# A change to a kernel

A Trainium2 kernel in Tile. Each change is traced through the code before it is run; then its result is given, and at the end why.

## The inputs

From the reference program:

~~~python
kernel_name = 'mk_seq_postln_d1_jaxref_r4_4c2e28'
~~~

The reference program's inputs, by name, type and shape:

~~~text
L0_attn_X: float32 [4, 2048, 256]
L0_attn_Wq: float32 [256, 256]
L0_attn_bq: float32 [256]
L0_attn_Wk: float32 [256, 256]
L0_attn_bk: float32 [256]
L0_attn_Wv: float32 [256, 256]
L0_attn_bv: float32 [256]
L0_ffn_router_w: float32 [256, 16]
L0_ffn_router_bias: float32 [16]
L0_ffn_expert_gate_w: float32 [15, 256, 128]
L0_ffn_expert_up_w: float32 [15, 256, 128]
L0_ffn_expert_down_w: float32 [15, 128, 256]
L0_ffn_conv_w: float32 [128, 256, 3]
L0_ffn_shared_up_w: float32 [256, 128]
L0_ffn_shared_down_w: float32 [128, 256]
~~~

## The kernel

This version passes the check below. Parts that the changes do not touch are left out, as marked.

~~~python
from contextlib import ExitStack
import concourse.bass as bass
import concourse.tile as tile
from concourse import mybir
from concourse.bass import ds
from concourse.masks import make_identity
from concourse._compat import with_exitstack
F32 = mybir.dt.float32
I32 = mybir.dt.int32
U32 = mybir.dt.uint32
AF = mybir.ActivationFunctionType
ALU = mybir.AluOpType
AX = mybir.AxisListType
PSUM = bass.MemoryType.PSUM
DRAM = bass.MemoryType.DRAM
P = 128
B, L, D = 4, 2048, 256
H, HD = 16, 16
BLK = 32
NB = L // BLK
NSEL = 256
NT = B * L
E, NI = 16, 128
TB = 512
NCHUNK = NT // TB
BIG = 1e30
GONE = -3e38
def bcast(ap, n):
    return ap.unsqueeze(len(ap.shape)).to_broadcast([*ap.shape, n])
def rep(ap, n):
    return ap.unsqueeze(1).to_broadcast([ap.shape[0], n, *ap.shape[1:]])
def constants(nc, pool):
# ... lines 33 to 43 stand in the diff
        t = pool.tile([P, 1], I32, tag=f"{name}_i", name=f"{name}_i")
        nc.vector.tensor_scalar(
            t, pi, shift, mask, op0=ALU.logical_shift_right, op1=ALU.bitwise_and
        )
# ... lines 48 to 51 left out
    j64 = bits("j64", 5, 3, 64)
# ... lines 53 to 55 left out
    base = pool.tile([P, 1], F32, tag="base", name="base")
    nc.vector.tensor_tensor(base, b1024, hh4, op=ALU.add)
    nc.vector.tensor_tensor(base, base, j1, op=ALU.add)
    modd = bits("modd", 4, 1, 2.0**-12)
    meven = pool.tile([P, 1], F32, tag="meven", name="meven")
    nc.vector.tensor_scalar(meven, modd, -1.0, 2.0**-12, op0=ALU.mult, op1=ALU.add)
    iota = pool.tile([P, 256], F32, tag="iota", name="iota")
    nc.gpsimd.iota(
        iota, pattern=[[1, 256]], base=0, channel_multiplier=0,
        allow_small_or_imprecise_dtypes=True,
    )
    eps = pool.tile([P, 1], F32, tag="eps", name="eps")
# ... lines 68 to 95 left out
    for a in range(2):
        half = slice(64 * a, 64 * a + 64)
        nc.vector.tensor_copy(
            pick[:, half].rearrange("p (e y x) -> p e y x", x=4, y=8),
            ident.rearrange("p (x a y e) -> p a e y x", x=4, a=2, y=8)[:, a],
        )
        nc.vector.tensor_copy(
            turn.rearrange("p (x a y e) -> p a e y x", x=4, a=2, y=8)[:, a],
# ... lines 104 to 119 stand in the diff
    ident = c["ident"]
    with ExitStack() as st:
        wp = st.enter_context(tc.tile_pool(name="a_w", bufs=1))
        p2 = st.enter_context(tc.tile_pool(name="a_2", bufs=3))
# ... lines 124 to 127 left out
        for i, (w, b) in enumerate(weights):
            wn = wp.tile([P, 2, D], F32, tag=f"wn{i}", name=f"wn{i}")
            nc.scalar.dma_start(out=wn, in_=w.rearrange("(o p) f -> p o f", p=P))
            bt = wp.tile([P, 2], F32, tag=f"bt{i}", name=f"bt{i}")
# ... lines 132 to 142 left out
        for ch in range(NCHUNK):
# ... lines 144 to 155 left out
            for i in range(3):
                for oc in range(2):
# ... lines 158 to 174 left out
                    eng = nc.sync if oc == 0 else nc.scalar
                    eng.dma_start(
                        out=tables[i][ds(ch * 16, 16), ds(oc * P, P), :].rearrange(
                            "n f q -> f n q"
                        ),
                        in_=pj.rearrange("p (n q) -> p n q", q=BLK),
                    )
def select_any(tc, c, sums, nd, keep):
    nc = tc.nc
    ident, iota = c["ident"], c["iota"]
    qsum, ksum, vsum = sums
    with ExitStack() as st:
        p1 = st.enter_context(tc.tile_pool(name="b_1", bufs=1))
# ... lines 188 to 193 stand in the diff
                band_i[half * 64 : half * 64 + 64, :],
                pattern=[[-1, NB]],
                base=0,
                channel_multiplier=1,
# ... lines 198 to 203 left out
        for par, m in enumerate((c["meven"], c["modd"])):
# ... lines 205 to 231 left out
        for b in range(B):
            for oc in range(2):
                for par in range(2):
                    eng = nc.sync if par == 0 else nc.scalar
# ... lines 236 to 245 left out
        at = p1.tile([P, NSEL], U32, tag="at", name="at")
# ... lines 247 to 263 left out
        blk = p1.tile([P, 2, NSEL], F32, tag="blk", name="blk")
# ... lines 265 to 275 left out
        nc.vector.tensor_scalar(
            code[:, 0:2, :], blk, 16.0, c["base"], op0=ALU.mult, op1=ALU.add
        )
        nc.vector.tensor_scalar(code[:, 2, :], qb, c["j64"], None, op0=ALU.add)
# ... lines 280 to 285 left out
            codeT.rearrange("p a t r -> p (a t r)"), code.rearrange("p a s -> p (a s)")
        )
        nc.vector.tensor_copy(keep["rows"], codeT[:, 0:2, :, :])
        nc.vector.tensor_copy(keep["code_f"], codeT[:, 3, :, :])
# ... lines 290 to 296 stand in the diff
        )
        nc.vector.tensor_copy(keep["code_s"], pc[:, 0:256].rearrange("p (t r) -> p t r", r=32))
        pth = psl.tile([P, 512], F32, tag="pl", name="pth")
        nc.tensor.transpose(pth[:, 0:P], top[:, NSEL // 8 - 1, 7:8].to_broadcast([P, P]), ident)
# ... lines 301 to 330 left out
        for g4 in range(8):
# ... lines 332 to 338 left out
            for i in range(4):
                n = 4 * g4 + i
                cc, oc, b = n // 8, (n // 4) % 2, n % 4
# ... lines 342 to 351 left out
def attend_any(tc, c, tables, keep, att):
    nc = tc.nc
    iota = c["iota"]
    rows_of = [t.rearrange("n (h d) q -> (n h) (d q)", d=HD) for t in tables]
    attv = att.rearrange("(b n q) (i j e d) -> b i j e n q d", b=B, n=NB, i=4, j=2, e=2)
    with ExitStack() as st:
        pg = st.enter_context(tc.tile_pool(name="c_g", bufs=3))
        p1 = st.enter_context(tc.tile_pool(name="c_1", bufs=1))
        p2 = st.enter_context(tc.tile_pool(name="c_2", bufs=2))
# ... lines 361 to 421 left out
            s["tiles"].append((sb, vt))
# ... lines 423 to 439 left out
            sb, vt = s["tiles"][tp]
# ... lines 441 to 472 left out
            hot = p1.tile([P, 8, 256], F32, tag="hot", name=f"hot{g}")
# ... lines 474 to 490 left out
            mx = p2.tile([P, 2, 33], F32, tag="mx", name=f"mx{g}")
# ... lines 492 to 558 left out
            s = {"tiles": []}
# ... lines 560 to 572 left out
NOFF = NSEL - NBAND
OT = (4 * NOFF + 31) // 32
# ... lines 575 to 584 left out
def prepare(tc, c, kf, x, weights, dram, nd, keep):
    nc = tc.nc
    ident = c["ident"]
    pe, dve, act, pool, sp = (
        InOrder(tc, e) for e in (nc.tensor, nc.vector, nc.scalar, nc.gpsimd, nc.sync)
    )
    with ExitStack() as st:
        wp = st.enter_context(tc.tile_pool(name="a_w", bufs=1))
        p1 = st.enter_context(tc.tile_pool(name="b_1", bufs=1))
        p2 = st.enter_context(tc.tile_pool(name="a_2", bufs=2))
# ... lines 595 to 598 left out
        pst = st.enter_context(tc.tile_pool(name="b_ps", bufs=1, space=PSUM))
# ... lines 600 to 606 left out
        for ch in range(3):
# ... lines 608 to 693 left out
        for half in range(2):
# ... lines 695 to 705 left out
        sums, qpar = [], []
# ... lines 707 to 711 left out
        off = p1.tile([P, 32, NB], F32, tag="off", name="off")
        lst = p1.tile([P, NB * NB // 2], F32, tag="lst", name="lst")
        R8 = ROUNDS * 8
        NS = OT * 32
# ... lines 716 to 824 left out
            at = p1.tile([P, R8], U32, tag="at", name="at")
# ... lines 826 to 909 left out
            blk = p1.tile([P, 2, NS], F32, tag="blk", name="blk")
# ... lines 911 to 949 left out
            dve.tensor_copy(keep["rows"][:, 0:2], coded[:, 0:2])
# ... lines 951 to 998 left out
        for ch in range(NCHUNK):
# ... lines 1000 to 1023 left out
        for g4 in range(9):
            if g4 < 8:
                lts[g4] = coarse_out(g4)
            ahead(1)
            if g4 > 0:
                coarse_sum(g4 - 1, lts.pop(g4 - 1))
# ... lines 1030 to 1036 stand in the diff
        InOrder(tc, e) for e in (nc.tensor, nc.vector, nc.scalar, nc.gpsimd, nc.sync)
    )
    def matmul(*args, **kw):
        return pe.matmul(*args, start=True, stop=True, **kw)
    rows_of = [dram[n].rearrange("n (h d) q -> (n h) (d q)", d=HD) for n in ("tabq", "tabk", "tabv")]
    NU = L // 256
    NX = L // P + 1
    NX0 = NX // 2 + 1
    GALL = 4 * B
    with ExitStack() as st:
        p1 = st.enter_context(tc.tile_pool(name="c_1", bufs=1))
        p2 = st.enter_context(tc.tile_pool(name="c_2", bufs=2))
        p3 = st.enter_context(tc.tile_pool(name="c_3", bufs=3))
        dp = st.enter_context(tc.tile_pool(name="c_d", bufs=1, space=DRAM))
        ps4 = st.enter_context(tc.tile_pool(name="c_p4", bufs=1, space=PSUM))
        ps2 = st.enter_context(tc.tile_pool(name="c_p2", bufs=1, space=PSUM))
        ps1 = st.enter_context(tc.tile_pool(name="c_p1", bufs=1, space=PSUM))
        NQ = 3
        KW = L + P
        qts, kts = [], []
        for i in range(NQ):
            qts.append(p1.tile([P, L], F32, tag=f"qt{i}", name=f"qt{i}"))
            kts.append(p1.tile([P, KW], F32, tag=f"kt{i}", name=f"kt{i}"))
        scratch = qts[NQ - 1]
        modf, k8, q8, t8 = (scratch[:, 256 * n : 256 * n + 256] for n in range(4))
        pool.iota(
            modf.rearrange("p (n q) -> p n q", q=BLK), pattern=[[1, 8], [0, BLK]], base=0,
            channel_multiplier=0, allow_small_or_imprecise_dtypes=True,
# ... lines 1065 to 1080 left out
        NO = 2
# ... lines 1082 to 1091 left out
        def begin(g):
            groups[g] = {
                "q": qts[g % NQ],
                "k": kts[g % NQ],
                "m": p3.tile([P, 2, 4, 8], F32, tag="m", name=f"m{g}"),
                "ob": p2.tile([P, 16, 4, 17], F32, tag="ob", name=f"ob{g}"),
            }
        def load(g, n):
# ... lines 1100 to 1112 left out
        def load_v(g, n, part):
# ... lines 1114 to 1122 left out
            x0, x1 = w0 + 2 * part, w0 + 2 * part + 2
            if n == 0 and part == 3:
                x1 = NX0
            if x0 == 0:
                pool.memset(v3[0:BLK, 0, :], 0.0)
            if x1 == NX:
                for q in range(1, 4):
                    pool.memset(v3[32 * q : 32 * q + 32, NX - 1 - w0, :], 0.0)
            a, z = max(x0, 1), min(x1, NX - 1)
            sp.dma_start(out=v3[BLK:P, x0 - w0 : z - w0, :], in_=src[0 : P - BLK, x0:z, :])
            sp.dma_start(
                out=v3[0:BLK, a - w0 : x1 - w0, :], in_=src[P - BLK : P, a - 1 : x1 - 1, :]
            )
        def row_max(g, u):
# ... lines 1137 to 1155 stand in the diff
        def lay_max(g, h):
            s = groups[g]
            pt = ps1.tile([P, 512], F32, tag="pt", name=f"pmt{g}_{h}")
            pe.transpose(pt[0:32, 0:P], s["m"][:, h].rearrange("p j w -> p (j w)"), ident)
            mt = p2.tile([32, P], F32, tag="mt", name=f"mt{g}_{h}")
            act.activation(mt, pt[0:32, 0:P], AF.Copy, scale=-1.0)
            for j in range(4):
                row = s["q"][32 * j + KROWS : 32 * j + KROWS + 1, 1024 * h : 1024 * h + 1024]
                sp.dma_start(
                    out=row.rearrange("o (w t) -> o w t", w=8), in_=mt[8 * j : 8 * j + 8, :]
                )
        def scores(g, u):
            s = groups[g]
            pa = ps4.tile([P, 4, 512], F32, tag="pa", name=f"ps{g}_{u}")
# ... lines 1170 to 1218 left out
        tiles = {}
# ... lines 1220 to 1265 left out
                d["pa"] = ps2.tile([P, 2, 8, 2, 32], F32, tag="px", name=f"pS{k}")
# ... lines 1267 to 1349 left out
        def off_scan(g):
            b, i = g // 4, g % 4
            s = groups[g]
            NS = OT * 32
# ... lines 1354 to 1369 left out
        def off_scale(g):
# ... lines 1371 to 1374 left out
            ts = range(OT * i // 4, (OT * i + OT - 1) // 4 + 1)
# ... lines 1376 to 1394 left out
        def off_hot(g, u):
            b, i = g // 4, g % 4
            s = groups[g]
            t0 = OT * i // 4
            if u == 0:
                code = p2.tile([P, 2, 3], F32, tag="codeg", name=f"codeg{g}")
                dve.tensor_scalar(
                    code, keep["code"][:, :, t0 : t0 + 3, b], -256.0 * i, None, op0=ALU.add
                )
                s["code"] = code
                s["hot"] = p1.tile([P, 2, 3, 256], F32, tag="hot", name=f"hot{g}")
                s["off"] = p2.tile([P, 18, 4, 16], F32, tag="oo", name=f"oo{g}")
            dve.tensor_tensor(
                s["hot"][:, u], rep(c["byq"], 3), bcast(s["code"][:, u], 256), op=ALU.is_equal
            )
        def off_sum(g, part):
# ... lines 1411 to 1433 stand in the diff
                dve.tensor_scalar(none, nm, 0.5, -1e9, op0=ALU.is_lt, op1=ALU.mult)
                dve.scalar_tensor_tensor(
                    mx, mx, 0.25, none, op0=ALU.mult, op1=ALU.add
                )
        def store_low(n):
            lv = keep["lw"].rearrange("p (c o b) x -> p b c o x", c=4, o=2)
            for cc in range(4):
                b, o, par = n // 4, n // 2 % 2, n % 2
                dst = dram["low"][b, 2 * o + cc // 2, :, :, 2 * (cc % 2) + par, :]
                sp.dma_start(
                    out=dst.rearrange("c w x -> w c x"),
                    in_=lv[par * 64 : par * 64 + 64, b, cc, o],
# ... lines 1446 to 1496 left out
        def merge_end(g):
# ... lines 1498 to 1501 left out
            for n in range(2):
                half = slice(8 * n, 8 * n + 8)
                sp.dma_start(
                    out=att[b * L : (b + 1) * L, 64 * i : 64 * i + 64].rearrange(
# ... lines 1506 to 1508 left out
                )
        sums = [p1.tile([P, 17, 32], F32, tag=f"o{t}", name=f"o{t}") for t in range(OT)]
        TURN = 2 * NU
        plan = [[] for _ in range(TURN * (GALL + 3))]
# ... lines 1513 to 1522 stand in the diff
        for g in range(GALL + 2):
            z, b, i = TURN * g, g // 4, g % 4
            if g < GALL and i == 0:
                for t in range(OT):
                    k, at = b * OT + t, z + 7 * t
                    put(at, off_scores, k, 0)
                    put(at, fetch, k + NO, 0)
                    put(at + 1, off_v, k)
                    put(at + 1, fetch, k + NO, 1)
                    put(at + 1, off_scores, k, 1)
                    put(at + 2, off_exp, k)
                    put(at + 2, fetch, k + NO, 2)
                    put(at + 3, off_turn, k)
# ... lines 1536 to 1540 left out
                    put(at + 6, off_store, k)
                    put(at + 6, take, k + NO, 1)
            if g < GALL:
                put(z + 11, lay_max, g, 0)
                put(z + TURN + 2, lay_max, g, 1)
                if g + 1 < GALL:
                    for n in range(8):
                        put(z + n + 2, load, g + 1, n)
            if 0 < g <= GALL:
                scan, scale, at = OWN[i]
                put(z + scan, off_pen, g - 1)
                put(z + scan, off_scan, g - 1)
                put(z + scan + 1, off_weights, g - 1)
# ... lines 1554 to 1560 stand in the diff
                        put(z + 2 + 2 * part, load_v, g - 1, 1, part)
            if g < GALL and g % 2 == 0:
                for part in range(4):
                    put(z + 11 + part, load_v, g, 0, part)
            if g > 1:
                put(z + 8, merge_exp, g - 2)
                put(z + 9, merge_weights, g - 2)
                put(z + 11, merge_band, g - 2)
                put(z + 12, merge_end, g - 2)
# ... lines 1570 to 1575 stand in the diff
        for n in range(8):
            load(0, n)
        for k in range(NO):
            blanks(k)
# ... lines 1580 to 1610 left out
def normalise(nc, pool, eps, z, out, name):
# ... lines 1612 to 1617 left out
    nc.scalar.activation(rs, mv[:, :, 1], AF.Sqrt, bias=eps)
    nc.vector.reciprocal(rs, rs)
    for j in range(4):
        nc.vector.tensor_scalar(
            out[:, j, :], z[:, j, :], mv[:, j, 0:1], rs[:, j : j + 1],
# ... lines 1623 to 1629 stand in the diff
MAXT = [(2 * n * TB + NE * (P - 1)) // P for n in SEGS]
TRASH = [n * P for n in MAXT]
def experts(tc, c, x, att, w, xs, out):
    nc = tc.nc
    ident, iota, eps = c["ident"], c["iota"], c["eps"]
    rw, rb, gw, uw, dw, cw, su, sd = w
    pe, dve, act, pool, sp = (
        InOrder(tc, e) for e in (nc.tensor, nc.vector, nc.scalar, nc.gpsimd, nc.sync)
    )
    with ExitStack() as st:
        wp = st.enter_context(tc.tile_pool(name="d_w", bufs=1))
        p1 = st.enter_context(tc.tile_pool(name="d_1", bufs=1))
        dp = st.enter_context(tc.tile_pool(name="d_d", bufs=1, space=DRAM))
        p2 = st.enter_context(tc.tile_pool(name="d_2", bufs=2))
        p3 = st.enter_context(tc.tile_pool(name="d_3", bufs=3))
        p4 = st.enter_context(tc.tile_pool(name="d_4", bufs=4))
        px = st.enter_context(tc.tile_pool(name="d_x", bufs=2))
        pg = st.enter_context(tc.tile_pool(name="d_g", bufs=6))
        ps_m = st.enter_context(tc.tile_pool(name="d_pm", bufs=2, space=PSUM))
        ps_h = st.enter_context(tc.tile_pool(name="d_ph", bufs=2, space=PSUM))
        ps_y = st.enter_context(tc.tile_pool(name="d_py", bufs=2, space=PSUM))
        ys = [dp.tile([TRASH[i], D], F32, tag=f"ys{i}", name=f"ys{i}") for i in range(NSEG)]
        accd = dp.tile([NT, D], F32, tag="accd", name="accd")
        dn = {}
        def load(ch):
            tok = ds(ch * TB, TB)
            d = dn[ch] = {}
            d["x"] = p3.tile([P, 4, D], F32, tag="xt", name=f"dx{ch}")
            sp.dma_start(out=d["x"], in_=x[tok, :].rearrange("(j p) f -> p j f", p=P))
# ... lines 1659 to 1674 stand in the diff
        act.dma_start(out=rbt, in_=rb.unsqueeze(0).to_broadcast([P, E]))
        cwn = wp.tile([P, D, 3], F32, tag="cwn", name="cwn")
        act.dma_start(out=cwn, in_=cw)
        sut = wp.tile([P, 2, NI], F32, tag="sut", name="sut")
        act.dma_start(out=sut, in_=su.rearrange("(k p) i -> p k i", p=P))
        sdt = wp.tile([P, D], F32, tag="sdt", name="sdt")
        act.dma_start(out=sdt, in_=sd)
        load(1)
        ones = wp.tile([P, 512], F32, tag="ones", name="ones")
        dve.memset(ones, 1.0)
        before = wp.tile([P, P], F32, tag="before", name="before")
        pool.memset(before, 1.0)
        pool.affine_select(
            out=before, in_=before, pattern=[[1, P]], compare_op=ALU.is_gt, fill=0.0,
            base=0, channel_multiplier=-1,
        )
        trash = wp.tile([P, 2, max(SEGT)], F32, tag="trash", name="trash")
        pool.iota(
            trash, pattern=[[P, 2], [2 * P, max(SEGT)]], base=0, channel_multiplier=1,
            allow_small_or_imprecise_dtypes=True,
# ... lines 1695 to 1697 left out
        def load_weights(e0):
# ... lines 1699 to 1720 left out
        seg_of = [i for i, n in enumerate(SEGS) for _ in range(n)]
        def begin(i):
            n = SEGT[i]
            def part(pl, tag, dt, k, *dims):
# ... lines 1725 to 1730 left out
            segs.append({
                "x1": part(px, "x1", F32, 1, D).rearrange("p (t f) -> p t f", f=D),
                "hot": part(px, "hot", F32, 2, E).rearrange("p (k e t) -> p k e t", k=2, e=E),
                "cnt": part(px, "cnt", F32, 1, E).rearrange("p (e t) -> p e t", e=E),
                "w": part(p3, "w", F32, 2).rearrange("p (k t) -> p k t", k=2),
                "pos": part(p3, "pos", I32, 2).rearrange("p (k t) -> p k t", k=2),
                "back": part(p3, "back", I32, 2).rearrange("p (k t) -> p k t", k=2),
                "sent": [],
                "of": px.tile([1, max(MAXT)], I32, tag="of", name=f"of{i}"),
            })
        def place_of(ch):
            i = seg_of[ch]
# ... lines 1743 to 1749 stand in the diff
            for j in range(4):
                dve.bn_stats(s[:, j, :], z[:, j, :])
            for j in range(4):
                dve.bn_aggr(mv[:, j, :], s[:, j, :])
            rs = p3.tile([P, 4], F32, tag="ln_rs", name=f"ln_rs{name}")
            act.activation(rs, mv[:, :, 1], AF.Sqrt, bias=eps)
# ... lines 1756 to 1766 left out
        def norm(ch):
            s, j0 = place_of(ch)
# ... lines 1769 to 1786 left out
        def logits(ch):
# ... lines 1788 to 1798 left out
            sc = p2.tile([P, 6, 4], F32, tag="sc", name=f"sc{ch}")
# ... lines 1800 to 1806 left out
        def gate(ch):
            d = dn[ch]
            xT = d["xT"]
            gp = ps_h.tile([P, TB], F32, tag="gp", name=f"gp{ch}")
            up = ps_h.tile([P, TB], F32, tag="up", name=f"up{ch}")
            for i in range(6):
                tap, k = i // 2, i % 2
                pe.matmul(
                    gp, lhsT=cwt[:, k, tap, :], rhs=xT[:, k, tap : tap + TB],
                    start=i == 0, stop=i == 5,
                )
            for k in range(2):
                pe.matmul(
                    up, lhsT=sut[:, k, :], rhs=xT[:, k, 2 : TB + 2], start=k == 0, stop=k == 1
# ... lines 1821 to 1828 stand in the diff
            pr, sc = d["pr"], d["sc"]
            dve.tensor_reduce(sc[:, 1, :], pr, axis=AX.X, op=ALU.add)
            dve.reciprocal(sc[:, 1, :], sc[:, 1, :])
            dve.tensor_tensor(pr, pr, bcast(sc[:, 1, :], E), op=ALU.mult)
            m8 = p2.tile([P, 4, 8], F32, tag="m8", name=f"m8_{ch}")
            i8 = p2.tile([P, 4, 8], U32, tag="i8", name=f"i8_{ch}")
# ... lines 1835 to 1840 stand in the diff
            dve.tensor_scalar(sc[:, 2, :], sc[:, 2, :], 1e-6, None, op0=ALU.add)
            dve.reciprocal(sc[:, 2, :], sc[:, 2, :])
            for i in range(2):
                o = s["hot"][:, i, :, j0 : j0 + 4]
                dve.tensor_tensor(
                    o, bcast(iota[:, 0:E], 4), rep(f2[:, :, i], E), op=ALU.is_equal
                )
                wt = s["w"][:, i, j0 : j0 + 4]
                dve.tensor_tensor(wt, m8[:, :, i], sc[:, 2, :], op=ALU.mult)
                dve.tensor_tensor(sc[:, 3 + i, :], wt, o[:, NE, :], op=ALU.mult)
                dve.tensor_tensor(wt, wt, sc[:, 3 + i, :], op=ALU.subtract)
            dve.tensor_tensor(sc[:, 5, :], sc[:, 3, :], sc[:, 4, :], op=ALU.add)
            dve.tensor_tensor(
                s["cnt"][:, :, j0 : j0 + 4],
                s["hot"][:, 0, :, j0 : j0 + 4],
# ... lines 1856 to 1883 stand in the diff
            cnt = s["cnt"].rearrange("p e t -> p (e t)")
            pa = ps_m.tile([P, TB], F32, tag="pm", name=f"pla{i}")
            pe.matmul(pa[:, 0:n], lhsT=before, rhs=cnt, start=True, stop=True)
            pb = ps_m.tile([P, TB], F32, tag="pm", name=f"plb{i}")
# ... lines 1888 to 1893 left out
            end, start, tiles, tend, adj = (sm[:, q, :] for q in range(5))
# ... lines 1895 to 1909 left out
            for k in range(2):
                hot = s["hot"][:, k]
# ... lines 1912 to 1930 left out
            dve.tensor_copy(s["of"][:, 0:mt], tf)
# ... lines 1932 to 1947 left out
        tiles = {}
# ... lines 1949 to 1972 left out
        def inner(i, t):
            d = tiles[i, t]
# ... lines 1975 to 1979 left out
            gu = ps_h.tile([P, TB], F32, tag="gp" if t % 2 else "up", name=f"gu{i}_{t}")
            for k in range(2):
                pe.matmul(
                    gu[:, 0 : 2 * NI], lhsT=d["xT"][:, k, :],
                    rhs=guw[:, ds(e, 1), k, :].rearrange("p o i -> p (o i)"),
                    start=k == 0, stop=k == 1,
# ... lines 1986 to 1993 stand in the diff
            pm = ps_m.tile([P, TB], F32, tag="pm", name=f"hT{i}_{t}")
            pe.transpose(pm[:, 0:P], d["h"], ident)
            hT = p3.tile([NI, P], F32, tag="hT", name=f"shT{i}_{t}")
            dve.tensor_copy(hT, pm[:, 0:P])
            d["hT"] = hT
        both = {}
        def outer(i, t):
            d = tiles.pop((i, t))
            py = ps_y.tile([P, 2, D], F32, tag="py", name=f"sy{i}_{t}")
            pe.matmul(
                py[:, 0, :], lhsT=d["hT"],
                rhs=dwt[:, ds(d["e"], 1), :].rearrange("p o f -> p (o f)"),
                start=True, stop=True,
            )
            if t % 2 == 0:
                both[i] = p3.tile([P, 2, D], F32, tag="sy", name=f"ysb{i}_{t}")
            act.copy(both[i][:, t % 2], py[:, 0, :])
            if t % 2 == 1:
                sp.dma_start(
                    out=ys[i][(t - 1) * P : (t + 1) * P, :].rearrange("(j p) f -> p j f", p=P),
                    in_=both[i],
                )
        fn = {}
        def final_load(ch):
            fn[ch] = {"got": []}
            acc = fn[ch]["acc"] = p3.tile([P, 4, D], F32, tag="acc", name=f"facc{ch}")
            sp.dma_start(
                out=acc, in_=accd[ds(ch * TB, TB), :].rearrange("(j p) f -> p j f", p=P)
# ... lines 2022 to 2027 stand in the diff
                    out=y, out_offset=None, in_=ys[seg_of[ch]],
                    in_offset=bass.IndirectOffsetOnAxis(
                        ap=s["back"][:, k, j0 + j : j0 + j + 1], axis=0
                    ),
                )
                fn[ch]["got"].append(y)
        def final_sum(ch, j):
            s, j0 = place_of(ch)
            acc, got = fn[ch]["acc"], fn[ch]["got"]
            for k in range(2):
                dve.scalar_tensor_tensor(
                    acc[:, j, :], got[2 * j + k], s["w"][:, k, j0 + j : j0 + j + 1],
                    acc[:, j, :], op0=ALU.mult, op1=ALU.add,
                )
        def final_stats(ch):
            fn[ch]["ln"] = stats(fn[ch]["acc"], f"b{ch}")
        def final_norm(ch):
            d = fn.pop(ch)
            ot = p3.tile([P, 4, D], F32, tag="at", name=f"dot{ch}")
            scale(d["acc"], ot, *d["ln"])
# ... lines 2048 to 2081 stand in the diff
                for j in range(4):
# ... lines 2083 to 2115 stand in the diff
                turn_h(*tile_at(n - 2))
@with_exitstack
def kernel_body(ctx: ExitStack, tc, x, wq, bq, wk, bk, wv, bv, *rest):
    *moe, out = rest
    nc = tc.nc
    xf = x.flatten_outer_dims()
    of = out.flatten_outer_dims()
    cpool = ctx.enter_context(tc.tile_pool(name="const", bufs=1))
    dpool = ctx.enter_context(tc.tile_pool(name="dram", bufs=1, space=DRAM))
    c = constants(nc, cpool)
    att = dpool.tile([NT, D], F32, tag="att", name="att")
    xs = [
# ... lines 2128 to 2132 left out
    dram = {
        "qT": dpool.tile([D, NT], F32, tag="qT", name="qT"),
        "kT": dpool.tile([D, NT], F32, tag="kT", name="kT"),
        "tabq": dpool.tile([B * NB, D, BLK], F32, tag="tabq", name="tabq"),
        "tabk": dpool.tile([B * NB, D, BLK], F32, tag="tabk", name="tabk"),
        "tabv": dpool.tile([B * NB, D, BLK], F32, tag="tabv", name="tabv"),
# ... lines 2139 to 2142 left out
    with tc.tile_pool(name="keepf", bufs=1) as kf:
        keep = {
            "rows": kf.tile([P, 3, OT, B], I32, tag="rows", name="rows"),
            "code": kf.tile([P, 2, OT, B], F32, tag="codes", name="codes"),
            "pen": kf.tile([P, 2, OT * 32], F32, tag="pens", name="pens"),
# ... lines 2148 to 2160 stand in the diff
                tables = [
                    dpool.tile([B * NB, D, BLK], F32, tag=f"tab{n}", name=f"tab{n}_any")
                    for n in "rst"
                ]
                keep = {}
# ... lines 2166 to 2174 left out
                ):
                    keep[name] = kp.tile(shape, dt, tag=name, name=name)
                with tc.tile_pool(name="sums", bufs=1) as sp:
                    sums = [
                        sp.tile([P, 2, B * NB], F32, tag=f"sum{n}", name=f"sum{n}") for n in "qkv"
                    ]
# ... lines 2181 to 2186 stand in the diff
    "L0_ffn_router_w", "L0_ffn_router_bias", "L0_ffn_expert_gate_w", "L0_ffn_expert_up_w",
    "L0_ffn_expert_down_w", "L0_ffn_conv_w", "L0_ffn_shared_up_w", "L0_ffn_shared_down_w",
]
_OUTS = [((B, L, D), "float32")]
def kernel(**inputs):
# ... lines 2192 to 2197 left out
    arrays, args = {}, []
    for name in _INS:
        a = _np.ascontiguousarray(inputs[name])
        arrays[f"in_{name}_dram"] = a
        args.append(
            nc.dram_tensor(
# ... lines 2204 to 2206 left out
    for i, (shape, dtype) in enumerate(_OUTS):
        dt = _mybir.dt.from_np(_np.dtype(dtype))
        args.append(nc.dram_tensor(f"out_{i}_dram", shape, dt, kind="ExternalOutput").ap())
# ... lines 2210 to 2213 left out
~~~

## The check

Each version is built for the chip and then run in the instruction-level simulator with its race detector on. The run must end, and the outputs must be finite and agree with the reference within bounds. A version can fail by a data race, a semaphore race, a deadlock, NaN or inf, wrong values, a read of memory that it has not written, or a refusal by the build. The simulator fills memory that was never written with NaN and refuses most reads of bytes that still belong to an earlier tile. Tile gives a tile its slot at its first write; tiles of one tag take their slots in the order in which the code first writes them, while other ready work may be reordered; a deadlock over slots is found when the kernel is built.

## Change 1, to the kernel above

~~~diff
--- before.py
+++ after.py
@@ -33,11 +33,6 @@
     c = {}
     ident = pool.tile([P, P], F32, tag="ident", name="ident")
     make_identity(nc, ident)
-    perm = pool.tile([P, P], F32, tag="perm", name="perm")
-    nc.vector.tensor_copy(
-        perm.rearrange("p (x y j) -> p x y j", x=4, y=8),
-        ident.rearrange("p (j y x) -> p x y j", j=4, y=8),
-    )
     pi = pool.tile([P, 1], I32, tag="pi", name="pi")
     nc.gpsimd.iota(pi, pattern=[[0, 1]], base=0, channel_multiplier=1)
     def bits(name, shift, mask, mul):
@@ -104,16 +99,17 @@
             ident[:, half].rearrange("p (e y x) -> p e y x", x=4, y=8),
         )
     byq = pool.tile([P, 256], F32, tag="byq", name="byq")
-    nc.gpsimd.iota(
-        byq.rearrange("p (c j w) -> p c j w", c=4, j=4),
-        pattern=[[1, 4], [64, 4], [4, 16]], base=0, channel_multiplier=0,
-        allow_small_or_imprecise_dtypes=True,
-    )
+    for h in range(2):
+        nc.gpsimd.iota(
+            byq[:, 128 * h : 128 * h + 128].rearrange("p (c j w) -> p c j w", c=4, j=2),
+            pattern=[[1, 4], [64, 2], [4, 16]], base=128 * h, channel_multiplier=0,
+            allow_small_or_imprecise_dtypes=True,
+        )
     c.update(
         one=one, half1=half1, base4=base4, kres=kres, qnext=qnext, qlast=qlast, qmask=qmask, krow=krow, kedge=kedge,
         qrow=qrow, pick=pick, turn=turn, byq=byq, i256=i256,
     )
-    c.update(ident=ident, perm=perm, j64=j64, base=base, modd=modd, meven=meven, iota=iota, eps=eps)
+    c.update(ident=ident, j64=j64, base=base, modd=modd, meven=meven, iota=iota, eps=eps)
     return c
 def project_any(tc, c, x, weights, tables, sums):
     nc = tc.nc
@@ -188,6 +184,11 @@
         p2 = st.enter_context(tc.tile_pool(name="b_2", bufs=2))
         pst = st.enter_context(tc.tile_pool(name="b_ps", bufs=1, space=PSUM))
         psl = st.enter_context(tc.tile_pool(name="b_pl", bufs=2, space=PSUM))
+        perm = p1.tile([P, P], F32, tag="perm", name="perm")
+        nc.vector.tensor_copy(
+            perm.rearrange("p (x y j) -> p x y j", x=4, y=8),
+            ident.rearrange("p (j y x) -> p x y j", j=4, y=8),
+        )
         band_i = p1.tile([P, NB], I32, tag="band_i", name="band_i")
         for half in range(2):
             nc.gpsimd.iota(
@@ -290,7 +291,7 @@
         pc = psl.tile([P, 512], F32, tag="pl", name="pc")
         nc.tensor.matmul(
             pc[:, 0:256],
-            lhsT=c["perm"],
+            lhsT=perm,
             rhs=codeT[:, 2, :, :].rearrange("p t r -> p (t r)"),
             start=True,
             stop=True,
@@ -1030,7 +1031,7 @@
         ahead(4)
         turned_codes()
         ahead(len(work))
-def attend(tc, c, dram, keep, att):
+def attend(tc, c, dram, keep, att, fills):
     nc = tc.nc
     ident = c["ident"]
     pe, dve, act, pool, sp = (
@@ -1137,19 +1138,19 @@
             s = groups[g]
             pa = ps4.tile([P, 4, 512], F32, tag="pa", name=f"pm{g}_{u}")
             for w in range(2):
-                for n in range(4):
+                for n in range(2):
                     for j in range(4):
-                        cc = (n + j) % 4
-                        blk = 8 * u + 4 * w + cc
+                        cc = (n + j) % 2
+                        t0 = 256 * u + 128 * w + 64 * cc
                         rows = slice(32 * j, 32 * j + KROWS)
                         matmul(
-                            pa[32 * cc : 32 * cc + 32, j, 96 * w : 96 * w + 96],
-                            lhsT=s["q"][rows, BLK * blk : BLK * blk + BLK],
-                            rhs=s["k"][rows, BLK * blk : BLK * blk + 96],
+                            pa[64 * cc : 64 * cc + 64, j, P * w : P * w + P],
+                            lhsT=s["q"][rows, t0 : t0 + 64],
+                            rhs=s["k"][rows, t0 : t0 + P],
                         )
             dve.tensor_reduce(
                 s["m"][:, u // 4, :, 2 * (u % 4) : 2 * (u % 4) + 2],
-                pa[:, :, 0:192].rearrange("p j (w k) -> p j w k", k=96),
+                pa[:, :, 0:256].rearrange("p j (w k) -> p j w k", k=P),
                 axis=AX.X,
                 op=ALU.max,
             )
@@ -1411,23 +1412,31 @@
             b, i = g // 4, g % 4
             s = groups[g]
             ts = range(OT * i // 4, (OT * i + OT - 1) // 4 + 1)
-            d0, d1 = (16, 18) if part == 0 else (4 * part - 4, 4 * part)
+            h, d0 = part % 2, 9 if part < 2 else 0
             ph = ps1.tile([P, 512], F32, tag="pt", name=f"ph{g}_{part}")
-            for d in range(d0, d1):
+            n = 32 * min(9, 17 - d0)
+            for k, t in enumerate(ts):
+                pe.matmul(
+                    ph[:, 0:n],
+                    lhsT=s["hot"][:, 0, k, P * h : P * h + P],
+                    rhs=sums[t][:, d0 : d0 + n // 32, :].rearrange("p d q -> p (d q)"),
+                    start=k == 0,
+                    stop=k == 2,
+                )
+            if d0:
                 for k, t in enumerate(ts):
-                    for cc in range(4):
-                        pe.matmul(
-                            ph[32 * cc : 32 * cc + 32, 64 * (d - d0) : 64 * (d - d0) + 64],
-                            lhsT=sums[t][:, d, :] if d < 17 else s["mx"][:, k, 0, :],
-                            rhs=s["hot"][:, d // 17, k, 64 * cc : 64 * cc + 64],
-                            start=k == 0,
-                            stop=k == 2,
-                        )
-            n = 64 * (d1 - d0)
-            act.copy(
-                s["off"][:, d0:d1].rearrange("p d j w -> p (d j w)"), ph[:, 0:n]
-            )
-            if part == 0:
+                    pe.matmul(
+                        ph[:, n : n + 32],
+                        lhsT=s["hot"][:, 1, k, P * h : P * h + P],
+                        rhs=s["mx"][:, k, 0, :],
+                        start=k == 0,
+                        stop=k == 2,
+                    )
+            dve.transpose(
+                s["off"][:, d0 : d0 + 9, 2 * h : 2 * h + 2].rearrange("p d j w -> p d (j w)"),
+                ph[:, 0:288].rearrange("p (d q) -> p d q", q=32),
+            )
+            if part == 1:
                 none = p2.tile([P, 64], F32, tag="none", name=f"none{g}")
                 nm = s["off"][:, 16].rearrange("p j w -> p (j w)")
                 mx = s["off"][:, 17].rearrange("p j w -> p (j w)")
@@ -1513,10 +1522,10 @@
         def put(slot, f, *args):
             plan[slot].append((f, args))
         OWN = {
-            0: (0, 3, (6, 9, 10, 13, 17)),
-            1: (4, 7, (11, 14, 15, 18, 22)),
-            2: (2, 5, (9, 12, 13, 16, 20)),
-            3: (0, 3, (7, 10, 11, 14, 15)),
+            0: (0, 3, (6, 9, 10, 13)),
+            1: (4, 7, (11, 14, 15, 18)),
+            2: (2, 5, (9, 12, 13, 16)),
+            3: (0, 3, (7, 10, 11, 14)),
         }
         for n in range(4 * B):
             put(n, store_low, n)
@@ -1554,7 +1563,7 @@
                 put(z + scale, off_scale, g - 1)
                 put(z + at[0] - 2, off_hot, g - 1, 0)
                 put(z + at[0] - 1, off_hot, g - 1, 1)
-                for part in range(5):
+                for part in range(4):
                     put(z + at[part], off_sum, g - 1, part)
                 if g % 2 == 1:
                     for part in range(4):
@@ -1570,6 +1579,8 @@
             if 0 < g <= GALL:
                 for cc in range(4):
                     put(z + 13 + cc, load_low, g - 1, cc)
+        for n, f in enumerate(fills):
+            put(TURN * GALL + 6 + n, f, sp)
         lists = {}
         begin(0)
         patterns(0)
@@ -1623,7 +1634,7 @@
             op0=ALU.subtract, op1=ALU.mult,
         )
 NE = E - 1
-SEGS = (3, 5, 5, 3)
+SEGS = (3, 4, 5, 4)
 NSEG = len(SEGS)
 CH0 = [sum(SEGS[:i]) for i in range(NSEG)]
 SEGT = [n * TB // P for n in SEGS]
@@ -1659,16 +1670,6 @@
             d["a"] = p3.tile([P, 4, D], F32, tag="at", name=f"da{ch}")
             sp.dma_start(out=d["a"], in_=att[tok, :].rearrange("(j p) f -> p j f", p=P))
         load(0)
-        zero = wp.tile([P, 1, D], F32, tag="zero", name="zero")
-        pool.memset(zero, 0.0)
-        def fill(i):
-            rows = xs[i][0 : TRASH[i], :].rearrange("(p n) f -> p n f", p=P)
-            for t0 in range(0, MAXT[i], 10):
-                n = min(10, MAXT[i] - t0)
-                pool.dma_start(
-                    out=rows[:, t0 : t0 + n], in_=zero.to_broadcast([P, n, D])
-                )
-        fill(0)
         rwt = wp.tile([P, 2, E], F32, tag="rwt", name="rwt")
         act.dma_start(out=rwt, in_=rw.rearrange("(k p) e -> p k e", p=P))
         rbt = wp.tile([P, E], F32, tag="rbt", name="rbt")
@@ -1743,7 +1744,7 @@
             return segs[i], 4 * (ch - CH0[i])
         def add(ch):
             d = dn[ch]
-            pool.tensor_tensor(d["x"], d["x"], d["a"], op=ALU.add)
+            (pool if ch else dve).tensor_tensor(d["x"], d["x"], d["a"], op=ALU.add)
         def stats(z, name):
             s = p3.tile([P, 4, 6], F32, tag="ln_st", name=f"ln_st{name}")
             mv = p3.tile([P, 4, 2], F32, tag="ln_mv", name=f"ln_mv{name}")
@@ -1821,8 +1822,7 @@
                 )
             sg = p2.tile([P, TB], F32, tag="sg", name=f"sg{ch}")
             act.activation(sg, gp, AF.Silu)
-            dve.tensor_tensor(sg, sg, up, op=ALU.mult)
-            d["h"] = sg
+            d["h"], d["up"] = sg, up
         def route(ch):
             s, j0 = place_of(ch)
             d = dn[ch]
@@ -1835,6 +1835,12 @@
             for j in range(4):
                 dve.max(out=m8[:, j, :], in_=pr[:, j, :])
                 dve.max_index(i8[:, j, :], m8[:, j, :], pr[:, j, :])
+            d["m8"], d["i8"] = m8, i8
+            dve.tensor_tensor(d["h"], d["h"], d["up"], op=ALU.mult)
+        def route_end(ch):
+            s, j0 = place_of(ch)
+            d = dn[ch]
+            m8, i8, sc = d["m8"], d["i8"], d["sc"]
             f2 = p2.tile([P, 4, 2], F32, tag="f2", name=f"f2_{ch}")
             dve.tensor_copy(f2, i8[:, :, 0:2])
             dve.tensor_tensor(sc[:, 2, :], m8[:, :, 0], m8[:, :, 1], op=ALU.add)
@@ -1856,28 +1862,31 @@
                 s["hot"][:, 1, :, j0 : j0 + 4],
                 op=ALU.add,
             )
-        def down(ch):
+        def residual(ch):
             d = dn[ch]
-            x1, share, h = d["x1"], d["sc"][:, 5, :], d["h"]
-            acc = p3.tile([P, 4, D], F32, tag="acc", name=f"acc{ch}")
+            x1, share = d["x1"], d["sc"][:, 5, :]
+            acc = d["acc"] = p3.tile([P, 4, D], F32, tag="acc", name=f"acc{ch}")
             for j in range(4):
                 dve.scalar_tensor_tensor(
                     acc[:, j, :], x1[:, j, :], share[:, j : j + 1], x1[:, j, :],
                     op0=ALU.mult, op1=ALU.add,
                 )
-            for half in range(2):
-                py = ps_y.tile([P, 2, D], F32, tag="py", name=f"py{ch}_{half}")
-                for jj in range(2):
-                    j = 2 * half + jj
-                    pe.matmul(
-                        py[:, jj, :], lhsT=h[:, j * P : j * P + P], rhs=sdt,
-                        start=True, stop=True,
-                    )
-                a2 = acc[:, 2 * half : 2 * half + 2, :]
-                dve.tensor_tensor(a2, a2, py, op=ALU.add)
-            act.dma_start(
-                out=accd[ds(ch * TB, TB), :].rearrange("(j p) f -> p j f", p=P), in_=acc
-            )
+        def down(ch, half):
+            d = dn[ch]
+            h, acc = d["h"], d["acc"]
+            py = ps_y.tile([P, 2, D], F32, tag="py", name=f"py{ch}_{half}")
+            for jj in range(2):
+                j = 2 * half + jj
+                pe.matmul(
+                    py[:, jj, :], lhsT=h[:, j * P : j * P + P], rhs=sdt,
+                    start=True, stop=True,
+                )
+            a2 = acc[:, 2 * half : 2 * half + 2, :]
+            dve.tensor_tensor(a2, a2, py, op=ALU.add)
+            if half == 1:
+                act.dma_start(
+                    out=accd[ds(ch * TB, TB), :].rearrange("(j p) f -> p j f", p=P), in_=acc
+                )
         def place(i):
             s, nt, mt = segs[i], SEGT[i], MAXT[i]
             n = E * nt
@@ -1986,8 +1995,11 @@
                 )
             sg = p3.tile([P, NI], F32, tag="ssg", name=f"ssg{i}_{t}")
             act.activation(sg, gu[:, 0:NI], AF.Silu)
+            d["sg"], d["gu"] = sg, gu
+        def inner_end(i, t):
+            d = tiles[i, t]
             h = p3.tile([P, NI], F32, tag="sh", name=f"sh{i}_{t}")
-            dve.tensor_tensor(h, sg, gu[:, NI : 2 * NI], op=ALU.mult)
+            dve.tensor_tensor(h, d.pop("sg"), d.pop("gu")[:, NI : 2 * NI], op=ALU.mult)
             d["h"] = h
         def turn_h(i, t):
             d = tiles[i, t]
@@ -2022,6 +2034,7 @@
             )
         def final_gather(ch, j):
             s, j0 = place_of(ch)
+            assert (seg_of[ch], MAXT[seg_of[ch]] - 1) not in tiles and seg_of[ch] in both
             for k in range(2):
                 y = pg.tile([P, D], F32, tag=f"y{k}", name=f"y{ch}_{j}_{k}")
                 pool.indirect_dma_start(
@@ -2048,34 +2061,42 @@
             act.dma_start(
                 out=out[ds(ch * TB, TB), :].rearrange("(j p) f -> p j f", p=P), in_=ot
             )
-        LEAD = 5 * SEGS[0] + 12
+        LEAD = 27
         order = [(i, t) for i in range(NSEG) for t in range(MAXT[i])]
-        first_of = [LEAD + sum(MAXT[:i]) for i in range(NSEG)]
+        end = LEAD + len(order)
+        DENSE = ((0, 4, 8), (12, 18, 28, 34), (66, 70, 74, 78, 82), (112, 117, 122, 127))
+        FINAL = (
+            (69, 76, 83), (115, 123, 143, 151), (169, 177, 185, 193, 201),
+            tuple(end + 4 + 4 * n for n in range(4)),
+        )
         plan = {}
         def put(slot, f, *args):
-            plan.setdefault(slot, []).append((f, args))
-        def put_dense(i, at, every):
-            put(max(at - 5, 0), begin, i)
-            for n in range(SEGS[i]):
-                ch, z = CH0[i] + n, at + every * n
+            plan.setdefault(max(slot, 0), []).append((f, args))
+        for n in range(3):
+            put(5 + 3 * n, load_weights, 5 * n)
+        for i in range(NSEG):
+            put(DENSE[i][0] - 5, begin, i)
+            for n, z in enumerate(DENSE[i]):
+                ch = CH0[i] + n
                 if ch > 1:
-                    put(max(z - 5, 0), load, ch)
-                put(z - 1 if ch else z, add, ch)
+                    put(z - 5, load, ch)
+                put(z - 1, add, ch)
                 put(z, norm_stats, ch)
                 put(z + 1, norm, ch)
                 put(z + 2, turn_x, ch)
                 put(z + 3, logits, ch)
-                put(z + 3, gate, ch)
+                put(z + 4, gate, ch)
                 put(z + 4, route, ch)
-                put(z + 5, down, ch)
-            z = at + every * (SEGS[i] - 1) + 6
+                put(z + 5, route_end, ch)
+                put(z + 6, residual, ch)
+                put(z + 7, down, ch, 0)
+                put(z + 8, down, ch, 1)
+            z = DENSE[i][-1] + 6
             put(z, place, i)
             for t in range(SEGT[i]):
                 put(z + 1 + t // 2, scatter, i, t)
-            return z
-        def put_final(i, at, every):
-            for n in range(SEGS[i]):
-                ch, z = CH0[i] + n, at + every * n
+            for n, z in enumerate(FINAL[i]):
+                ch = CH0[i] + n
                 put(z, final_load, ch)
                 for j in range(4):
                     put(z + j, final_gather, ch, j)
@@ -2083,33 +2104,20 @@
                     put(z + j + 5, final_sum, ch, j)
                 put(z + 9, final_stats, ch)
                 put(z + 10, final_norm, ch)
-        put_dense(0, 0, 3)
-        for n in range(3):
-            put(4 + 2 * n, load_weights, 5 * n)
-        for i in range(NSEG):
-            z, m = first_of[i], MAXT[i]
-            if i + 1 < NSEG:
-                put(z - 4 if i else LEAD - 14, fill, i + 1)
-            if i > 0:
-                put_final(i - 1, z + 6, (m - 18) // SEGS[i - 1])
-            if i == 0:
-                put_dense(1, 3 * SEGS[0] + 2, 6)
-            elif i + 1 < NSEG:
-                put_dense(i + 1, z + 2, (m - 24) // SEGS[i + 1])
-        end = LEAD + len(order)
-        put_final(NSEG - 1, end + 4, 4)
-        for slot in range(max(max(plan), end + 4) + 1):
+        for slot in range(max(max(plan), end + 5) + 1):
             n = slot - LEAD
             def tile_at(k):
                 return order[k] if 0 <= k < len(order) else None
             if tile_at(n + 6) and (n + 6) % 2 == 0:
                 rows(*tile_at(n + 6))
+            if tile_at(n - 4):
+                outer(*tile_at(n - 4))
             if tile_at(n):
                 inner(*tile_at(n))
             for f, args in plan.get(slot, ()):
                 f(*args)
-            if tile_at(n - 3):
-                outer(*tile_at(n - 3))
+            if tile_at(n):
+                inner_end(*tile_at(n))
             if tile_at(n + 2):
                 turn(*tile_at(n + 2))
             if tile_at(n - 2):
@@ -2148,13 +2156,26 @@
             "flag": kf.tile([1, 1], I32, tag="flag", name="flag"),
             "lw": kf.tile([P, 32, 18], F32, tag="lw", name="lw"),
         }
+        zero = kf.tile([P, 1, 64], F32, tag="zero", name="zero")
+        nc.gpsimd.memset(zero, 0.0)
+        def fill(rows, n):
+            return lambda eng: eng.dma_start(
+                out=rows.rearrange("p n (k f) -> p (n k) f", f=64),
+                in_=zero.to_broadcast([P, n * (D // 64), 64]),
+            )
+        fills = []
+        for i in range(NSEG):
+            rows = xs[i][0 : TRASH[i], :].rearrange("(p n) f -> p n f", p=P)
+            for t0 in range(0, MAXT[i], 10):
+                n = min(10, MAXT[i] - t0)
+                fills.append(fill(rows[:, t0 : t0 + n], n))
         prepare(tc, c, kf, xf, weights, dram, nd, keep)
         flag = nc.values_load(
             keep["flag"], min_val=0, max_val=1,
             skip_runtime_bounds_check_because="the result of a comparison",
         )
         with tc.If(flag == 1) as arms:
-            attend(tc, c, dram, keep, att)
+            attend(tc, c, dram, keep, att, fills)
         with arms.Else():
             with ExitStack() as st:
                 kp = st.enter_context(tc.tile_pool(name="keep", bufs=1))
@@ -2181,6 +2202,8 @@
                     project_any(tc, c, xf, weights, tables, sums)
                     select_any(tc, c, sums, nd, keep)
                 attend_any(tc, c, tables, keep, att)
+                for f in fills:
+                    f(nc.sync)
     experts(tc, c, xf, att, moe, xs, of)
 _INS = [
     "L0_attn_X", "L0_attn_Wq", "L0_attn_bq", "L0_attn_Wk", "L0_attn_bk", "L0_attn_Wv", "L0_attn_bv",
~~~

### Trace

1. Hunks in order.
 - `perm` moves from the constants pool to `b_1` in `select_any`, and its matmul reads the local name.
 - `byq` is filled by two iotas.
 - `attend` gains `fills`.
 - `row_max` uses 64x128 blocks in `pa`.
 - `off_sum` swaps operands, uses one `ph` bank for 288 columns, then `dve.transpose`. It has four parts, and `OWN` is shortened to match.
 - The fills go into the attend plan. `SEGS` becomes (3, 4, 5, 4).
 - The old `zero`/`fill` in `experts` go. `add(0)` runs on VectorE.
 - `route`, `down` and `inner` are split, and `outer` moves to n-4.
 - `DENSE` and `FINAL` tables replace the formulas. The new `zero` sits in `kf`, and the other arm issues the fills on `nc.sync`.

2. `perm`: is it written before it is read? The copy from `ident` comes at the top of `select_any`, ahead of `lhsT=perm`. The constants pool loses 512 B, while `b_1` gains 512 B and `kf` 256 B, so growth is 256 B at most. Other readers of `c["perm"]` would be in left-out lines.

3. `byq` and `off_sum`: does the output keep its meaning?
 - Old column 64c+16j+w held c+64j+4w. New column 128h+32c+16j'+w holds 128h+c+64j'+4w, which is the same value with j=2h+j'.
 - Matmul: `lhsT` is hot [128,128] and `rhs` is sums [128, n], so `ph[32c+16j'+w, 32d+q]`.
 - Transposing each 32x32 block gives off[32c+q, d, 2h+j', w]. The old matmul wrote off[32c+q, d, j, w], so they are equal.

4. `off_sum` sizes.
 - Parts 0 and 1 have d0=9 and n=32*min(9,8)=256, then `mx` fills 256:288 as d=17. Parts 2 and 3 have d0=0 and n=288, covering d 0..8. All of 0..17 is covered for both halves.
 - 288 fp32 fit one bank.
 - Does the second group's `start` damage the first? The Trainium skill's PSUM page says first_mm clears bits for the bank, not data. The first group has already issued its k==2 matmul and adds nothing later, so its data stands.

5. Transpose operands: the source is PSUM fp32 read by VectorE, the output is SBUF fp32, with one input. The output slice is [128, 9, 32], row step 64, unit inner step; blocks are 32x32 on both sides. VectorE may read PSUM. The skill gives 32x32 blocks for this path and does not say how a three-dimensional pattern is taken. Its natural reading is one block per d, as step 3 needs.

6. `if part == 1`: are rows 16 and 17 complete? Part 0 wrote j 0:2 and part 1 writes j 2:4, both before the mask reads. `off_hot` for u=0 and 1 sits at at[0]-2 and at[0]-1, as before. The last part is now at at[3], at most 18, or slot 2 of the next turn. `merge_exp` is at 8 there, and the next `hot` write is at 7 (9-2). Reads of `sums` end earlier than before and start at the same slot.

7. `row_max`.
 - u=7, w=1, cc=1 gives t0=1792+128+64=1984 and keys to 2112, under KW=2176. The old last read also ended at 63*32+96=2112.
 - Output partitions are 64cc..+64 with columns P*w..+128, so 256 columns are written. The reduction reads exactly 0:256.
 - Do row tiles meet in one bank? Row tile 32j always writes bank j, so two row tiles never share one.
 - Query 128w+p stays on partition p. The maximum now runs over 128 keys, a superset of the 96. It is carried as the negated row in `lay_max`. Whether a larger subtrahend shared by the sums cancels on normalising rests on the merge, which is left out.

8. Fills.
 - MAXT: (3072+1905)//128=38, 6001//128=46, 7025//128=54, 46. Fill counts are 4+5+6+5=20.
 - Slots are 16*16+6=262 to 281, and the plan has 16*19=304. `f(sp)` matches the lambda, and `n` is bound by the call.
 - Pattern: "p n (k f) -> p (n k) f" has k step 64 and n step 256=4*64, so it merges. The source broadcasts [P,1,64], which the memset wrote beforehand. A repeated source is legal in a DMA.
 - Both arms fill rows 0:TRASH before `experts`, so gaps never read as NaN.

9. `experts` order, segment 0. `begin` goes to slot 0 and is put before `add(0)` and `norm_stats`. Place is at 14 and scatters at 15..20. The first `rows` is at slot 27-6=21, after them. Segment 1: place 40, rows 59. Segment 2: place 88, scatters to 98, rows 105. Segment 3: place 133, scatters to 141, rows 159.

10. Gathers against `ys`. Last outers: 27+37+4=68, 27+83+4=114, 27+137+4=168, 27+183+4=214. FINAL starts at 69, 115, 169 and 215. All last t are odd, so the pair store is issued, and each assert holds since `pop` came earlier.

11. Slots of `acc` (three). FINAL[0] holds 69..79, 76..86, 83..93. Dense residuals are at 72, 76, 80, 84, 88, each released at +2.
 - At slot 76 the final load comes first, with 69 live and 72 released at 74. The residual at 76 makes three. Would strict rotation hand it the tile of 69, released only at 79? Tile allocates from free slots, and the tile of 72 is free, so no cycle forms.
 - Slot 84: 76, 83 and itself, three. Slots 115, 118, 123, 123: 115, 123 and itself, three. Tail interval 4: 215 ends at 225 before 227.

12. Other rings. `y` tags: gather at s, sum at s+5 ahead of that slot's gather, so at most five live in code order for six buffers. `sh`: written at t, read at t+2 after the write, three for three. `hT`: two live. `w`/`back` of segment 3 are first written after 117, and segment 0's readers end by 93. `sg` is read at z+8 and reused at z+12 at the earliest.

13. PSUM `gp`/`up`: `inner` writes one, `gate` another, and `inner_end` comes in the same slot after `route`. PE needs a third buffer of the tag that both use only two slots later, after VectorE's earlier queue work. `gate` precedes `route` in slot z+4, and `d["h"]` is multiplied before `down` at z+7. No wait points backwards.

14. Forecast: the index maps, bounds, rings and segment deadlines close. The riskiest new access is the `dve.transpose` from `ph[:, 0:288]` into the strided `off` slice, closed by the fp32 32-wide blocks and the `byq` order of step 3. The `acc` ring comes second, closed by the free tile of slot 72. A pass is the likely result.

Verdict before the run: it passes the check (chance of passing: 80 in 100).

### Result

The version passed the check. It also gave the right result on a Trainium2 chip.

## Why change 1 passed

A near version produced NaN or inf:

~~~text
NonfiniteError: ys1_43418 has 2304 nan elements, 7.03125% of the runs that the gather moves
~~~

From that version to this one:

~~~diff
--- before.py
+++ after.py
@@ -2035,4 +2035,5 @@
         def final_gather(ch, j):
             s, j0 = place_of(ch)
+            assert (seg_of[ch], MAXT[seg_of[ch]] - 1) not in tiles and seg_of[ch] in both
             for k in range(2):
                 y = pg.tile([P, D], F32, tag=f"y{k}", name=f"y{ch}_{j}_{k}")
@@ -2066,5 +2067,5 @@
         DENSE = ((0, 4, 8), (12, 18, 28, 34), (66, 70, 74, 78, 82), (112, 117, 122, 127))
         FINAL = (
-            (68, 75, 82), (113, 121, 143, 151), (168, 176, 184, 192, 200),
+            (69, 76, 83), (115, 123, 143, 151), (169, 177, 185, 193, 201),
             tuple(end + 4 + 4 * n for n in range(4)),
         )
~~~

Likely the easiest place to break it is the `ys` gather. Nothing in dependency tracking makes a gather wait for a store issued after it in code order, so `FINAL` must place each segment's first `final_gather` after its last `outer`, which issues the last paired store.

MAXT is 38, 46, 54, 46 and `outer` runs at LEAD + k + 4, so the last outers fall at slots 68, 114, 168 and 214. `FINAL` starts at 69, 115, 169 and end + 4 = 215. The added `assert` requires the last tile to have left `tiles`.

The near version started segment 1 at 113. Tile 45 of that segment was stored at 114, and its pair store covers tiles 44 and 45, so the gathers of j = 0 read `ys[1]` before those 256 rows were written. The message names ys1. Its 2304 elements are 9 rows of 256, and 7.03125% is 9/128, one gather of 128 rows. The near starts 68 and 168 only tie with their last outers, and `outer` runs ahead of the planned functions in a slot, so they were safe.

The deciding rule, a read follows the write it needs in program order, comes from the code; the message shows the unwritten rows.

The trace in hindsight. Step 10 decided it: "Last outers" at 68, 114, 168, 214 against starts 69, 115, 169, 215, with `pop` ahead of the gather. Recounted, these hold.

Step 12 is false in "first written after 117": `route_end` of the first chunk of segment 3 runs at 112 + 5 = 117 and writes `w` there. The conclusion stands, since segment 0's last `final_sum` is at 83 + 8 = 91.

Step 14 ranks the transpose and the `acc` ring as riskiest, though the near failure lies in step 10's schedule. Step 5 rested on a natural reading of the three-dimensional transpose, and step 7 left the merge unseen; the passing check and correct chip result settle both for these inputs. The build settles step 11's question about the free `acc` slot.

To carry over. When a hand-written slot table replaces computed offsets, compute each segment's last producer slot, including order within a slot, and compare it with the first gather of that segment's DRAM rows.
